# A change to a kernel

A Trainium2 kernel in Tile for eight cores. Each change is traced through the code before it is run; then its result is given, and at the end why.

## The inputs

From the reference program:

~~~python
kernel_name = 'mk_adj_preln_d1_adj_128_a03a24'
_drawn_inputs = setup_float32
def setup_float32(seed: int = 0):
    np.random.seed(seed)
    _w = jnp.asarray
    def _rec_inputs():
        import jax
        import jax.numpy as jnp
        _gk = jax.random.key(0)
        x = -0.000929 + 1 * jax.random.normal(jax.random.fold_in(_gk, 1), (8192, 128), jnp.float32)
        _a = jax.random.bernoulli(jax.random.fold_in(_gk, 2), 0.000976562, (8192, 8192))
        _a = jnp.logical_or(_a, jnp.eye(8192, dtype=bool))
        _af = _a.astype(jnp.float32)
        _af = _af * jax.random.uniform(jax.random.fold_in(_gk, 3), (8192, 8192), jnp.float32, 0.05, 1e+09)
        adj = _af
        return x, adj
    x, adj = _rec_inputs()
    def _L0_gnn_setup():
        import jax, jax.numpy as jnp
        import numpy as np
        N, F_IN, F_OUT, H = (8192, 128, 128, 4)
        NEG = -1000000000.0
        key = jax.random.key(0)
        k1, k2, k3, k4, k5 = jax.random.split(key, 5)
        x = jax.random.normal(k1, (N, F_IN), dtype=jnp.float32)
        edge = jax.random.uniform(k2, (N, N)) < 0.05
        mask = jnp.where(edge, 0.0, NEG).astype(jnp.float32)
        def xavier(k, shape, fan_in, fan_out):
            lim = float(np.sqrt(6.0 / (fan_in + fan_out)))
            return jax.random.uniform(k, shape, minval=-lim, maxval=lim, dtype=jnp.float32)
        W = xavier(k3, (H, F_IN, F_OUT), F_IN, F_OUT)
        a_src = xavier(k4, (H, F_OUT), F_OUT, 1)
        a_tgt = xavier(k5, (H, F_OUT), F_OUT, 1)
        return {'x': x, 'mask': mask, 'W': W, 'a_src': a_src, 'a_tgt': a_tgt}
    _L0_gnn_all = _L0_gnn_setup()
    _L0_gnn_in = {k: v for k, v in _L0_gnn_all.items() if k in ('W', 'a_src', 'a_tgt', )}
    del _L0_gnn_all
    return {
        "x": x,
        "adj": adj,
        "L0_gnn_W": _L0_gnn_in["W"],
        "L0_gnn_a_src": _L0_gnn_in["a_src"],
        "L0_gnn_a_tgt": _L0_gnn_in["a_tgt"],
    }
def setup_float32(seed=0):
    import zlib
    import numpy as np
    out = dict(_drawn_inputs(seed))
    spreads = {}
    factors = {}
    for name, (base, spread) in spreads.items():
        noise = np.random.default_rng([zlib.crc32(name.encode()), seed]).standard_normal(out[name].shape)
        drawn = base * np.exp(spread * noise) if base else spread * noise
        out[name] = jnp.asarray(drawn.astype(out[name].dtype))
    for name, factor in factors.items():
        out[name] = (out[name] * factor).astype(out[name].dtype)
    return out
def setup_inputs():
    return {k: jnp.asarray(v).astype(jnp.bfloat16) for k, v in setup_float32(0).items()}
~~~

## The kernel

This version passes the check below.

~~~python
from contextlib import ExitStack
from concourse import mybir, masks
import concourse.bass as bass
from concourse.kernels.custom_comms.mesh import tile_mesh_allgather_device
dt = mybir.dt
AF = mybir.ActivationFunctionType
ALU = mybir.AluOpType
AX = mybir.AxisListType
GROUPS = [list(range(8))]
NC = 8
RT = 8
H = 4
BW = 112
SW = 64
def input_shard_spec():
    rows = ("core_a", "core_b", "hbm")
    return {"x": (rows, None), "adj": (rows, None)}
SIZES = ((8,) * 8, (16,) * 4, (16,) * 4, (16, 16, 16, 8, 4, 2, 2))
LAG = 6
NMAX = 16
def is_v(h, j):
    return (j * 3) % 10 >= 3
def kernel(tc, ins, outs):
    nc = tc.nc
    f32, bf, f16 = dt.float32, dt.bfloat16, dt.float16
    x, adj = ins["x"], ins["adj"]
    Wd, asd, atd = ins["L0_gnn_W"], ins["L0_gnn_a_src"], ins["L0_gnn_a_tgt"]
    out = outs[0]
    with (
        tc.sbuf_pool(name="const", bufs=1) as cp,
        tc.sbuf_pool(name="work", bufs=2) as wp,
        tc.psum_pool(name="xps", bufs=3) as xp,
        tc.psum_pool(name="accps", bufs=1) as accp,
        ExitStack() as stack,
    ):
        prostack = ExitStack()
        pr = prostack.enter_context(tc.sbuf_pool(name="pro", bufs=1))
        xj = pr.tile([128, RT, 128], bf, name="xj")
        xo = cp.tile([128, RT, 128], bf, name="xo")
        wsb = cp.tile([128, H, 128], bf, name="wsb")
        abc = pr.tile([128, 2 * H, 128], bf, name="abc")
        nc.sync.dma_start(out=xj[:], in_=x[:, :].rearrange("(b p) f -> p b f", p=128))
        nc.scalar.dma_start(out=wsb[:], in_=Wd[:, :, :].rearrange("h f o -> f h o"))
        nc.scalar.dma_start(out=abc[:, 0:H, :], in_=asd[:, :].unsqueeze(0).to_broadcast([128, H, 128]))
        nc.scalar.dma_start(out=abc[:, H:2 * H, :], in_=atd[:, :].unsqueeze(0).to_broadcast([128, H, 128]))
        nc.sync.dma_start(out=xo[:], in_=x[:, :].rearrange("(p b) f -> p b f", p=128))
        adjt = [cp.tile([128, 10, 1024], bf, name=f"adj{k}") for k in range(2)]
        def load_adj(g):
            t = adjt[g % 2]
            c = g % NC
            cols = slice(c * 1024, c * 1024 + 1024)
            for hf in range(2):
                r0 = hf * 512
                nc.sync.dma_start(
                    out=t[0:BW, hf * 5:hf * 5 + 4, :],
                    in_=adj[r0:r0 + 448, cols].rearrange("(b p) j -> p b j", p=BW),
                )
                nc.sync.dma_start(out=t[0:SW, hf * 5 + 4, :], in_=adj[r0 + 448:r0 + 512, cols])
            return t
        idf = pr.tile([128, 128], f32, name="idf")
        idb = cp.tile([128, 128], bf, name="idb")
        idh = cp.tile([128, 128], f16, name="idh")
        ones = pr.tile([128, 128], f32, name="ones")
        masks.make_identity(nc, idf[:])
        nc.vector.tensor_copy(out=idb[:], in_=idf[:])
        nc.vector.tensor_copy(out=idh[:], in_=idf[:])
        nc.vector.memset(ones[:], 1.0)
        onesb = pr.tile([1, 1024], bf, name="onesb")
        nc.vector.memset(onesb[:], 1.0)
        for k in range(2):
            nc.scalar.dma_start(out=adjt[k][BW:BW + 1, :, :], in_=onesb[:].unsqueeze(1).to_broadcast([1, 10, 1024]))
            for q in (4, 9):
                nc.scalar.dma_start(out=adjt[k][SW:SW + 1, q, :], in_=onesb[:])
        aug = cp.tile([128, H, 2, 512], bf, name="aug")
        nc.gpsimd.memset(aug[:], 0.0)
        nc.gpsimd.tensor_copy(
            out=aug[0:BW, :, :, 0:448].rearrange("p h s (b k) -> p (h s) b k", b=4),
            in_=idb[0:BW, 0:BW].unsqueeze(1).unsqueeze(1).to_broadcast([BW, 2 * H, 4, BW]),
        )
        nc.gpsimd.tensor_copy(
            out=aug[0:SW, :, :, 448:512].rearrange("p h s k -> p (h s) k"),
            in_=idb[0:SW, 0:SW].unsqueeze(1).to_broadcast([SW, 2 * H, SW]),
        )
        hpay = cp.tile([128, 1024], bf, name="hpay")
        stpay = cp.tile([128, 64], f32, name="stpay")
        pay0 = hpay[:]
        bst = pr.tile([128, RT, 6], f32, name="bst")
        mv = pr.tile([128, RT, 2], f32, name="mv")
        rstd = pr.tile([128, RT], f32, name="rstd")
        hn = pr.tile([128, RT, 128], bf, name="hn")
        for b in range(RT):
            nc.vector.bn_stats(out=bst[:, b, :], in_=xj[:, b, :])
        for b in range(RT):
            nc.vector.bn_aggr(out=mv[:, b, :], in_=bst[:, b, :])
        nc.vector.tensor_scalar(out=rstd[:], in0=mv[:, :, 1], scalar1=1e-5, scalar2=None, op0=ALU.add)
        nc.scalar.activation(rstd[:], rstd[:], AF.Sqrt)
        nc.vector.reciprocal(out=rstd[:], in_=rstd[:])
        warm = pr.tile([128, 1], f32, name="warm")
        nc.scalar.activation(warm[:], rstd[:, 0:1], AF.Exp, scale=0.0)
        for b in range(RT):
            nc.vector.tensor_scalar(out=hn[:, b, :], in0=xj[:, b, :], scalar1=mv[:, b, 0:1], scalar2=rstd[:, b:b + 1], op0=ALU.subtract, op1=ALU.mult)
        nc.vector.tensor_scalar(out=pay0, in0=hn[:].rearrange("p b f -> p (b f)"), scalar1=0.0, scalar2=None, op0=ALU.max)
        prod = pr.tile([128, H, 128], f32, name="prod")
        wst = pr.tile([128, 2 * H], f32, name="wst")
        wstb = pr.tile([128, 2 * H], bf, name="wstb")
        for k in range(2):
            nc.vector.tensor_tensor(out=prod[:], in0=wsb[:], in1=abc[:, k * H:(k + 1) * H, :], op=ALU.mult)
            nc.vector.tensor_reduce(out=wst[:, k * H:(k + 1) * H], in_=prod[:], op=ALU.add, axis=AX.X)
        nc.vector.tensor_copy(out=wstb[:], in_=wst[:])
        wrep = cp.tile([128, H, 128], bf, name="wrep")
        nc.vector.tensor_copy(out=wrep[:], in_=wst[:, 0:H].unsqueeze(2).to_broadcast([128, H, 128]))
        hT = cp.tile([128, 1024], bf, name="hT")
        hTp = xp.tile([128, 1024], bf, name="X")
        for b in range(RT):
            nc.tensor.transpose(hTp[:, b * 128:b * 128 + 128], pay0[:, b * 128:b * 128 + 128], idb[:])
        nc.vector.tensor_copy(out=hT[:], in_=hTp[:])
        stp = xp.tile([128, RT, 2 * H], f32, name="X")
        for b in range(RT):
            nc.tensor.matmul(stp[:, b, :], hT[:, b * 128:b * 128 + 128], wstb[:], start=(b == 0), stop=True, skip_group_check=True)
        nc.vector.tensor_copy(out=stpay[:], in_=stp[:].rearrange("p b k -> p (b k)"))
        all0 = cp.tile([128, NC, 1024], bf, name="all0")
        allst = cp.tile([128, NC, 64], f32, name="allst")
        tile_mesh_allgather_device(tc, allst[:], stpay[:], "R p f -> S p R f", replica_groups=GROUPS, stream="st")
        tile_mesh_allgather_device(tc, all0[:], hpay[:], "R p f -> S p R f", replica_groups=GROUPS, stream="h")
        s08 = cp.tile([128, H, 1024], f16, name="s08")
        smx = cp.tile([128, H], f32, name="smx")
        def score_row(h):
            sp = xp.tile([128, 1024], f32, name="X")
            for hf in range(2):
                nc.tensor.matmul(sp[:, hf * 512:hf * 512 + 512], wrep[:, h, :], hT[:, hf * 512:hf * 512 + 512])
            srow = wp.tile([1, 2, 512], bf, name="srow")
            nc.vector.tensor_scalar(out=srow[0:1, :, :].rearrange("p s k -> p (s k)"), in0=sp[0:1, :], scalar1=0.2, scalar2=None, op0=ALU.mult)
            nc.scalar.activation(s08[:, h, :], sp[:], AF.Copy, scale=0.8)
            nc.vector.tensor_reduce(out=smx[:, h:h + 1], in_=sp[:], op=ALU.max, axis=AX.X)
            nc.sync.dma_start(out=aug[BW:BW + 1, h, :, 0:448], in_=srow[:, :, 0:448])
            nc.sync.dma_start(out=aug[SW:SW + 1, h, :, 448:512], in_=srow[:, :, 448:512])
        score_row(0)
        NJ = NC * RT
        nthr = cp.tile([128, H, NJ], f32, name="nthr")
        base = cp.tile([128, H, NJ], f32, name="base")
        def thresholds(c0, c1, h):
            n = (c1 - c0) * RT
            js = slice(c0 * RT, c1 * RT)
            tcol = allst[:, c0:c1, :].rearrange("p r (b k) -> p r b k", k=2 * H)[:, :, :, H + h]
            zt = wp.tile([128, NC, RT], f32, name="zt", bufs=1)
            z = zt[:, c0:c1, :]
            nv = nthr[:, h, js].rearrange("p (r b) -> p r b", b=RT)
            bv = base[:, h, js].rearrange("p (r b) -> p r b", b=RT)
            nc.vector.tensor_scalar(out=nv, in0=tcol, scalar1=-0.8, scalar2=None, op0=ALU.mult)
            nc.vector.tensor_scalar(out=z, in0=tcol, scalar1=smx[:, h:h + 1], scalar2=None, op0=ALU.add)
            nc.vector.scalar_tensor_tensor(out=z, in0=z, scalar=0.2, in1=z, op0=ALU.mult, op1=ALU.max)
            nc.vector.tensor_tensor(out=bv, in0=tcol, in1=z, op=ALU.subtract)
        thresholds(0, 1, 0)
        prostack.close()
        wtp = stack.enter_context(tc.sbuf_pool(name="wts", bufs=34, reuse_waits="tile"))
        amax = cp.tile([128, NJ], f32, name="amax")
        racc = cp.tile([128, 1024], f32, name="racc")
        def col_max(g, t):
            c = g % NC
            t1 = wp.tile([128, 4, 1024], bf, name="t1", bufs=1)
            nc.vector.tensor_tensor(out=t1[0:BW], in0=t[0:BW, 0:4, :], in1=t[0:BW, 5:9, :], op=ALU.max)
            nc.vector.tensor_tensor(out=t1[0:BW, 0:2, :], in0=t1[0:BW, 0:2, :], in1=t1[0:BW, 2:4, :], op=ALU.max)
            nc.vector.tensor_tensor(out=t1[0:BW, 0, :], in0=t1[0:BW, 0, :], in1=t1[0:BW, 1, :], op=ALU.max)
            for k in (4, 9):
                nc.vector.tensor_tensor(out=t1[0:SW, 0, :], in0=t1[0:SW, 0, :], in1=t[0:SW, k, :], op=ALU.max)
            tp = xp.tile([128, RT, BW], bf, name="X")
            for b in range(RT):
                nc.tensor.transpose(tp[:, b, :], t1[0:BW, 0, b * 128:b * 128 + 128], idb[0:BW, 0:BW])
            js = slice(c * RT, c * RT + RT)
            nc.vector.tensor_reduce(out=amax[:, js], in_=tp[:], op=ALU.max, axis=AX.X)
        def open_group(h, j0, n):
            js = slice(j0, j0 + n)
            bias = wp.tile([128, NMAX], f32, name="bias")
            pay = wp.tile([128, 2, n], f32, name="pay")
            nc.vector.tensor_tensor(out=bias[:, 0:n], in0=base[:, h, js], in1=amax[:, js], op=ALU.subtract)
            nc.vector.tensor_tensor(out=pay[:, 0, :], in0=amax[:, js], in1=base[:, h, js], op=ALU.subtract)
            return bias, pay
        def tile_y(h, j):
            y = wp.tile([128, 1024], f16, name="y", bufs=3)
            nc.vector.tensor_scalar(out=y[:], in0=s08[:, h, :], scalar1=nthr[:, h, j:j + 1], scalar2=None, op0=ALU.max)
            return y
        def tile_w(h, j, t, q, bias, pay, y):
            jt = j % RT
            w = wtp.tile([128, 1024], bf, name="w")
            X = xp.tile([128, 1024], f32, name="X")
            if y is not None:
                for hf in range(2):
                    nc.tensor.matmul(X[:, hf * 512:hf * 512 + 512], idh[:], y[:, hf * 512:hf * 512 + 512], start=True, stop=True, skip_group_check=True)
            for hf in range(2):
                for b in range(5):
                    k, n = (BW + 1, BW) if b < 4 else (SW + 1, SW)
                    o = hf * 512 + b * BW
                    nc.tensor.matmul(
                        X[:, o:o + n], t[0:k, hf * 5 + b, jt * 128:jt * 128 + 128], aug[0:k, h, hf, b * BW:b * BW + n],
                        start=(y is None and b == 0), stop=True, skip_group_check=True,
                    )
            src = X
            if y is None:
                src = wp.tile([128, 1024], f32, name="xv", bufs=2)
                nc.vector.scalar_tensor_tensor(out=src[:], in0=s08[:, h, :], scalar=nthr[:, h, j:j + 1], in1=X[:], op0=ALU.max, op1=ALU.add)
            nc.scalar.activation(w[:], src[:], AF.Exp, bias=bias[:, q:q + 1], accum_out=pay[:, 1, q:q + 1])
            return w
        def send(n, pay):
            ev = wp.tile([128, NC, 2, n], f32, name="ev")
            tile_mesh_allgather_device(
                tc, ev[:].rearrange("p r k q -> p r (k q)"), pay[:].rearrange("p k a -> p (k a)"),
                "R p f -> S p R f", replica_groups=GROUPS, stream="l",
            )
            return ev
        def receive(j0, n, pay, ev):
            mx = wp.tile([128, NMAX], f32, name="mx")
            d = wp.tile([128, NC + 1, NMAX], f32, name="d")
            el = wp.tile([128, NC, NMAX], f32, name="el")
            lg = wp.tile([128, NMAX], f32, name="lg")
            cc = wp.tile([128, NMAX], f32, name="cc")
            hc = wp.tile([128, NMAX, 128], bf, name="hc")
            nc.vector.tensor_reduce(out=mx[:, 0:n], in_=ev[:, :, 0, :].rearrange("p r q -> p q r"), op=ALU.max, axis=AX.X)
            nc.vector.tensor_tensor(out=d[:, 0:NC, 0:n], in0=ev[:, :, 0, :], in1=mx[:, 0:n].unsqueeze(1).to_broadcast([128, NC, n]), op=ALU.subtract)
            nc.vector.tensor_tensor(out=d[:, NC, 0:n], in0=pay[:, 0, :], in1=mx[:, 0:n], op=ALU.subtract)
            nc.scalar.activation(d[:, :, 0:n], d[:, :, 0:n], AF.Exp)
            nc.vector.tensor_tensor(out=el[:, :, 0:n], in0=d[:, 0:NC, 0:n], in1=ev[:, :, 1, :], op=ALU.mult)
            nc.vector.tensor_reduce(out=lg[:, 0:n], in_=el[:, :, 0:n].rearrange("p r q -> p q r"), op=ALU.add, axis=AX.X)
            nc.vector.reciprocal(out=lg[:, 0:n], in_=lg[:, 0:n])
            nc.vector.tensor_tensor(out=cc[:, 0:n], in0=lg[:, 0:n], in1=d[:, NC, 0:n], op=ALU.mult)
            for q in range(n):
                c, jt = divmod(j0 + q, RT)
                eng = nc.gpsimd if n > 4 else nc.vector
                eng.tensor_scalar(
                    out=hc[:, q, :], in0=all0[:, c, jt * 128:jt * 128 + 128],
                    scalar1=cc[:, q:q + 1], scalar2=1.0, op0=ALU.mult, op1=ALU.mult,
                )
            return hc
        acc = {}
        def main(h, j, hcq, w):
            if h not in acc:
                acc[h] = accp.tile([128, 1024], f32, name="acc")
            for hf in range(2):
                nc.tensor.matmul(
                    acc[h][:, hf * 512:hf * 512 + 512], hcq, w[:, hf * 512:hf * 512 + 512],
                    start=(j == 0), stop=(j == NJ - 1),
                )
        def finish(h):
            z = wp.tile([128, 1024], bf, name="z", bufs=1)
            nc.vector.tensor_copy(out=z[:], in_=acc[h][:])
            v = xp.tile([128, RT, 128], f32, name="X")
            for b in range(RT):
                zb = z[:].rearrange("f (p b) -> f b p", b=RT)
                hb = hT[:].rearrange("f (p b) -> f b p", b=RT)
                nc.tensor.matmul(v[:, b, :], zb[:, b, :], wsb[:, h, :], start=(b % 4 == 0), stop=True, skip_group_check=True)
                nc.tensor.matmul(v[:, b, :], hb[:, b, :], idb[:], start=False, stop=True, skip_group_check=True)
            vf = v[:].rearrange("p b o -> p (b o)")
            mn = wp.tile([128, 1024], f32, name="mn", bufs=1)
            nc.vector.tensor_scalar(out=mn[:], in0=vf, scalar1=0.0, scalar2=None, op0=ALU.min)
            nc.scalar.activation(mn[:], mn[:], AF.Exp)
            if h == 0:
                nc.vector.scalar_tensor_tensor(out=racc[:], in0=vf, scalar=0.0, in1=mn[:], op0=ALU.max, op1=ALU.add)
            else:
                nc.vector.scalar_tensor_tensor(out=mn[:], in0=vf, scalar=0.0, in1=mn[:], op0=ALU.max, op1=ALU.add)
                nc.vector.tensor_tensor(out=racc[:], in0=racc[:], in1=mn[:], op=ALU.add)
        groups = []
        for h in range(H):
            j0 = 0
            for n in SIZES[h]:
                groups.append((h, j0, n))
                j0 += n
        order = [(h, j) for h in range(H) for j in range(NJ)]
        at = {0: load_adj(0), 1: load_adj(1)}
        col_max(0, at[0])
        todo = []
        pend = None
        ys = {}
        def want_y(k):
            if k < len(order) and not is_v(*order[k]):
                ys[k] = tile_y(*order[k])
        for k in range(2):
            want_y(k)
        k = 0
        for gi, (h, j0, n) in enumerate(groups):
            bias, pay = open_group(h, j0, n)
            ws = []
            for q in range(n):
                j = j0 + q
                g = h * NC + j // RT
                lag = min(LAG, n - 1)
                if pend is not None and q == lag:
                    ph, pj, pn, ppay, pev, pws = pend
                    hc = receive(pj, pn, ppay, pev)
                    todo += [(ph, pj + i, hc[:, i, :], pws[i]) for i in range(pn)]
                    pend = None
                want_y(k + 2)
                ws.append(tile_w(h, j, at[g], q, bias, pay, ys.pop(k, None)))
                for _ in range(-(-len(todo) // (n - q)) if q >= lag else 0):
                    main(*todo.pop(0))
                if j % RT == RT - 1 and g + 2 < H * NC:
                    at[g + 2] = load_adj(g + 2)
                if j % RT == 3 and h == 0 and g + 1 < NC:
                    if g == 0:
                        thresholds(1, NC, 0)
                    col_max(g + 1, at[g + 1])
                if h + 1 < H and j == 40:
                    score_row(h + 1)
                    thresholds(0, NC, h + 1)
                k += 1
            if h > 0 and j0 == 0:
                finish(h - 1)
            pend = (h, j0, n, pay, send(n, pay), ws)
        ph, pj, pn, ppay, pev, pws = pend
        hc = receive(pj, pn, ppay, pev)
        for i in range(pn):
            main(ph, pj + i, hc[:, i, :], pws[i])
        finish(H - 1)
        stack.close()
        fp = stack.enter_context(tc.sbuf_pool(name="finp", bufs=1, reuse_waits="tile"))
        res = cp.tile([128, 1024], bf, name="res")
        nc.vector.tensor_scalar(out=racc[:], in0=racc[:], scalar1=0.25, scalar2=-1.0, op0=ALU.mult, op1=ALU.add)
        nc.vector.tensor_tensor(out=res[:], in0=racc[:], in1=xo[:].rearrange("p b f -> p (b f)"), op=ALU.add)
        fin = fp.tile([128, NC, 1024], bf, name="fin")
        tile_mesh_allgather_device(tc, fin[:], res[:], "R p f -> S p R f", replica_groups=GROUPS)
        nc.sync.dma_start(out=out[:, :].rearrange("(r p b) f -> p r (b f)", r=NC, p=128), in_=fin[:])
~~~

## The check

Each version is built for the chip and then run in the instruction-level simulator with its race detector on. The run must end, and the outputs must be finite and agree with the reference within bounds. A version can fail by a data race, a semaphore race, a deadlock, NaN or inf, wrong values, a read of memory that it has not written, or a refusal by the build. The simulator fills memory that was never written with NaN and refuses most reads of bytes that still belong to an earlier tile. Tile gives a tile its slot at its first write; tiles of one tag take their slots in the order in which the code first writes them, while other ready work may be reordered; a deadlock over slots is found when the kernel is built.

## Change 1, to the kernel above

~~~diff
--- before.py
+++ after.py
@@ -15,11 +15,14 @@
 def input_shard_spec():
     rows = ("core_a", "core_b", "hbm")
     return {"x": (rows, None), "adj": (rows, None)}
-SIZES = ((8,) * 8, (16,) * 4, (16,) * 4, (16, 16, 16, 8, 4, 2, 2))
-LAG = 6
+SIZES = ((8,) * 8, (16,) * 4, (16,) * 4, (16, 16, 16, 8, 4, 4))
+SEND = 3
+RECV = 8
 NMAX = 16
-def is_v(h, j):
-    return (j * 3) % 10 >= 3
+BIG = 6.0e4
+KINDS = ("PQVQPQVQVQPQVQQV", "VPVVVQVPVVVVVPVV")
+def kind(h, j):
+    return KINDS[min(h, 1)][j % 16]
 def kernel(tc, ins, outs):
     nc = tc.nc
     f32, bf, f16 = dt.float32, dt.bfloat16, dt.float16
@@ -122,16 +125,17 @@
         allst = cp.tile([128, NC, 64], f32, name="allst")
         tile_mesh_allgather_device(tc, allst[:], stpay[:], "R p f -> S p R f", replica_groups=GROUPS, stream="st")
         tile_mesh_allgather_device(tc, all0[:], hpay[:], "R p f -> S p R f", replica_groups=GROUPS, stream="h")
-        s08 = cp.tile([128, H, 1024], f16, name="s08")
+        s08 = {}
         smx = cp.tile([128, H], f32, name="smx")
         def score_row(h):
             sp = xp.tile([128, 1024], f32, name="X")
             for hf in range(2):
                 nc.tensor.matmul(sp[:, hf * 512:hf * 512 + 512], wrep[:, h, :], hT[:, hf * 512:hf * 512 + 512])
+            s08[h] = wp.tile([128, 1024], f16, name="s08")
             srow = wp.tile([1, 2, 512], bf, name="srow")
-            nc.vector.tensor_scalar(out=srow[0:1, :, :].rearrange("p s k -> p (s k)"), in0=sp[0:1, :], scalar1=0.2, scalar2=None, op0=ALU.mult)
-            nc.scalar.activation(s08[:, h, :], sp[:], AF.Copy, scale=0.8)
+            nc.scalar.activation(srow[0:1, :, :].rearrange("p s k -> p (s k)"), sp[0:1, :], AF.Copy, scale=0.2)
             nc.vector.tensor_reduce(out=smx[:, h:h + 1], in_=sp[:], op=ALU.max, axis=AX.X)
+            nc.vector.tensor_scalar(out=s08[h][:], in0=sp[:], scalar1=0.8, scalar2=BIG, op0=ALU.mult, op1=ALU.min)
             nc.sync.dma_start(out=aug[BW:BW + 1, h, :, 0:448], in_=srow[:, :, 0:448])
             nc.sync.dma_start(out=aug[SW:SW + 1, h, :, 448:512], in_=srow[:, :, 448:512])
         score_row(0)
@@ -146,42 +150,49 @@
             z = zt[:, c0:c1, :]
             nv = nthr[:, h, js].rearrange("p (r b) -> p r b", b=RT)
             bv = base[:, h, js].rearrange("p (r b) -> p r b", b=RT)
-            nc.vector.tensor_scalar(out=nv, in0=tcol, scalar1=-0.8, scalar2=None, op0=ALU.mult)
+            nc.vector.tensor_scalar(out=nv, in0=tcol, scalar1=-0.8, scalar2=BIG, op0=ALU.mult, op1=ALU.min)
+            nc.vector.tensor_scalar(out=nv, in0=nv, scalar1=-BIG, scalar2=None, op0=ALU.max)
             nc.vector.tensor_scalar(out=z, in0=tcol, scalar1=smx[:, h:h + 1], scalar2=None, op0=ALU.add)
             nc.vector.scalar_tensor_tensor(out=z, in0=z, scalar=0.2, in1=z, op0=ALU.mult, op1=ALU.max)
             nc.vector.tensor_tensor(out=bv, in0=tcol, in1=z, op=ALU.subtract)
         thresholds(0, 1, 0)
         prostack.close()
-        wtp = stack.enter_context(tc.sbuf_pool(name="wts", bufs=34, reuse_waits="tile"))
+        wtp = stack.enter_context(tc.sbuf_pool(name="wts", bufs=29, reuse_waits="tile"))
         amax = cp.tile([128, NJ], f32, name="amax")
         racc = cp.tile([128, 1024], f32, name="racc")
         def col_max(g, t):
             c = g % NC
             t1 = wp.tile([128, 4, 1024], bf, name="t1", bufs=1)
-            nc.vector.tensor_tensor(out=t1[0:BW], in0=t[0:BW, 0:4, :], in1=t[0:BW, 5:9, :], op=ALU.max)
-            nc.vector.tensor_tensor(out=t1[0:BW, 0:2, :], in0=t1[0:BW, 0:2, :], in1=t1[0:BW, 2:4, :], op=ALU.max)
-            nc.vector.tensor_tensor(out=t1[0:BW, 0, :], in0=t1[0:BW, 0, :], in1=t1[0:BW, 1, :], op=ALU.max)
-            for k in (4, 9):
-                nc.vector.tensor_tensor(out=t1[0:SW, 0, :], in0=t1[0:SW, 0, :], in1=t[0:SW, k, :], op=ALU.max)
-            tp = xp.tile([128, RT, BW], bf, name="X")
-            for b in range(RT):
-                nc.tensor.transpose(tp[:, b, :], t1[0:BW, 0, b * 128:b * 128 + 128], idb[0:BW, 0:BW])
+            def fold(o, i0, i1):
+                return lambda: nc.vector.tensor_tensor(out=o, in0=i0, in1=i1, op=ALU.max)
+            yield fold(t1[0:BW, 0:2, :], t[0:BW, 0:2, :], t[0:BW, 2:4, :])
+            yield fold(t1[0:BW, 2:4, :], t[0:BW, 5:7, :], t[0:BW, 7:9, :])
+            yield fold(t1[0:BW, 0:2, :], t1[0:BW, 0:2, :], t1[0:BW, 2:4, :])
+            yield fold(t1[0:BW, 0, :], t1[0:BW, 0, :], t1[0:BW, 1, :])
+            yield fold(t1[0:SW, 0, :], t1[0:SW, 0, :], t[0:SW, 4, :])
+            yield fold(t1[0:SW, 0, :], t1[0:SW, 0, :], t[0:SW, 9, :])
+            tp = []
+            def flip():
+                tp.append(xp.tile([128, RT, BW], bf, name="X"))
+                for b in range(RT):
+                    nc.tensor.transpose(tp[0][:, b, :], t1[0:BW, 0, b * 128:b * 128 + 128], idb[0:BW, 0:BW])
+            yield flip
             js = slice(c * RT, c * RT + RT)
-            nc.vector.tensor_reduce(out=amax[:, js], in_=tp[:], op=ALU.max, axis=AX.X)
+            yield lambda: nc.vector.tensor_reduce(out=amax[:, js], in_=tp[0][:], op=ALU.max, axis=AX.X)
         def open_group(h, j0, n):
             js = slice(j0, j0 + n)
-            bias = wp.tile([128, NMAX], f32, name="bias")
-            pay = wp.tile([128, 2, n], f32, name="pay")
+            bias = wp.tile([128, NMAX], f32, name="bias", bufs=4)
+            pay = wp.tile([128, 2, n], f32, name="pay", bufs=4)
             nc.vector.tensor_tensor(out=bias[:, 0:n], in0=base[:, h, js], in1=amax[:, js], op=ALU.subtract)
             nc.vector.tensor_tensor(out=pay[:, 0, :], in0=amax[:, js], in1=base[:, h, js], op=ALU.subtract)
             return bias, pay
         def tile_y(h, j):
-            y = wp.tile([128, 1024], f16, name="y", bufs=3)
-            nc.vector.tensor_scalar(out=y[:], in0=s08[:, h, :], scalar1=nthr[:, h, j:j + 1], scalar2=None, op0=ALU.max)
+            y = wp.tile([128, 1024], f16, name="y", bufs=6)
+            eng = nc.vector if kind(h, j) == "Q" else nc.gpsimd
+            eng.tensor_scalar(out=y[:], in0=s08[h][:], scalar1=nthr[:, h, j:j + 1], scalar2=None, op0=ALU.max)
             return y
-        def tile_w(h, j, t, q, bias, pay, y):
+        def fill(h, j, t, y):
             jt = j % RT
-            w = wtp.tile([128, 1024], bf, name="w")
             X = xp.tile([128, 1024], f32, name="X")
             if y is not None:
                 for hf in range(2):
@@ -194,41 +205,46 @@
                         X[:, o:o + n], t[0:k, hf * 5 + b, jt * 128:jt * 128 + 128], aug[0:k, h, hf, b * BW:b * BW + n],
                         start=(y is None and b == 0), stop=True, skip_group_check=True,
                     )
+            return X
+        def weigh(h, j, X, y, bias, pay, q):
+            kd = kind(h, j)
+            w = wtp.tile([128, 1024], bf, name="w")
             src = X
-            if y is None:
-                src = wp.tile([128, 1024], f32, name="xv", bufs=2)
-                nc.vector.scalar_tensor_tensor(out=src[:], in0=s08[:, h, :], scalar=nthr[:, h, j:j + 1], in1=X[:], op0=ALU.max, op1=ALU.add)
+            if kd == "V":
+                src = wp.tile([128, 1024], f32, name="xv", bufs=3)
+                nc.vector.scalar_tensor_tensor(out=src[:], in0=s08[h][:], scalar=nthr[:, h, j:j + 1], in1=X[:], op0=ALU.max, op1=ALU.add)
             nc.scalar.activation(w[:], src[:], AF.Exp, bias=bias[:, q:q + 1], accum_out=pay[:, 1, q:q + 1])
             return w
         def send(n, pay):
-            ev = wp.tile([128, NC, 2, n], f32, name="ev")
+            ev = wp.tile([128, NC, 2, n], f32, name="ev", bufs=4)
             tile_mesh_allgather_device(
                 tc, ev[:].rearrange("p r k q -> p r (k q)"), pay[:].rearrange("p k a -> p (k a)"),
                 "R p f -> S p R f", replica_groups=GROUPS, stream="l",
             )
             return ev
-        def receive(j0, n, pay, ev):
+        def receive(n, pay, ev):
             mx = wp.tile([128, NMAX], f32, name="mx")
             d = wp.tile([128, NC + 1, NMAX], f32, name="d")
             el = wp.tile([128, NC, NMAX], f32, name="el")
             lg = wp.tile([128, NMAX], f32, name="lg")
-            cc = wp.tile([128, NMAX], f32, name="cc")
-            hc = wp.tile([128, NMAX, 128], bf, name="hc")
+            cc = wp.tile([128, NMAX], f32, name="cc", bufs=4)
             nc.vector.tensor_reduce(out=mx[:, 0:n], in_=ev[:, :, 0, :].rearrange("p r q -> p q r"), op=ALU.max, axis=AX.X)
             nc.vector.tensor_tensor(out=d[:, 0:NC, 0:n], in0=ev[:, :, 0, :], in1=mx[:, 0:n].unsqueeze(1).to_broadcast([128, NC, n]), op=ALU.subtract)
             nc.vector.tensor_tensor(out=d[:, NC, 0:n], in0=pay[:, 0, :], in1=mx[:, 0:n], op=ALU.subtract)
             nc.scalar.activation(d[:, :, 0:n], d[:, :, 0:n], AF.Exp)
-            nc.vector.tensor_tensor(out=el[:, :, 0:n], in0=d[:, 0:NC, 0:n], in1=ev[:, :, 1, :], op=ALU.mult)
-            nc.vector.tensor_reduce(out=lg[:, 0:n], in_=el[:, :, 0:n].rearrange("p r q -> p q r"), op=ALU.add, axis=AX.X)
-            nc.vector.reciprocal(out=lg[:, 0:n], in_=lg[:, 0:n])
-            nc.vector.tensor_tensor(out=cc[:, 0:n], in0=lg[:, 0:n], in1=d[:, NC, 0:n], op=ALU.mult)
-            for q in range(n):
-                c, jt = divmod(j0 + q, RT)
-                eng = nc.gpsimd if n > 4 else nc.vector
-                eng.tensor_scalar(
-                    out=hc[:, q, :], in0=all0[:, c, jt * 128:jt * 128 + 128],
-                    scalar1=cc[:, q:q + 1], scalar2=1.0, op0=ALU.mult, op1=ALU.mult,
-                )
+            def rest():
+                nc.vector.tensor_tensor(out=el[:, :, 0:n], in0=d[:, 0:NC, 0:n], in1=ev[:, :, 1, :], op=ALU.mult)
+                nc.vector.tensor_reduce(out=lg[:, 0:n], in_=el[:, :, 0:n].rearrange("p r q -> p q r"), op=ALU.add, axis=AX.X)
+                nc.vector.reciprocal(out=lg[:, 0:n], in_=lg[:, 0:n])
+                nc.vector.tensor_tensor(out=cc[:, 0:n], in0=lg[:, 0:n], in1=d[:, NC, 0:n], op=ALU.mult)
+            return cc, rest
+        def scale(eng, j, cc, q):
+            c, jt = divmod(j, RT)
+            hc = wp.tile([128, 128], bf, name="hc", bufs=8)
+            eng.tensor_scalar(
+                out=hc[:], in0=all0[:, c, jt * 128:jt * 128 + 128],
+                scalar1=cc[:, q:q + 1], scalar2=1.0, op0=ALU.mult, op1=ALU.mult,
+            )
             return hc
         acc = {}
         def main(h, j, hcq, w):
@@ -236,7 +252,7 @@
                 acc[h] = accp.tile([128, 1024], f32, name="acc")
             for hf in range(2):
                 nc.tensor.matmul(
-                    acc[h][:, hf * 512:hf * 512 + 512], hcq, w[:, hf * 512:hf * 512 + 512],
+                    acc[h][:, hf * 512:hf * 512 + 512], hcq[:], w[:, hf * 512:hf * 512 + 512],
                     start=(j == 0), stop=(j == NJ - 1),
                 )
         def finish(h):
@@ -265,50 +281,79 @@
                 j0 += n
         order = [(h, j) for h in range(H) for j in range(NJ)]
         at = {0: load_adj(0), 1: load_adj(1)}
-        col_max(0, at[0])
-        todo = []
-        pend = None
+        for op in col_max(0, at[0]):
+            op()
+        thresholds(1, NC, 0)
         ys = {}
         def want_y(k):
-            if k < len(order) and not is_v(*order[k]):
+            if k < len(order) and kind(*order[k]) != "V":
                 ys[k] = tile_y(*order[k])
-        for k in range(2):
-            want_y(k)
-        k = 0
+        gof, first = {}, {}
         for gi, (h, j0, n) in enumerate(groups):
-            bias, pay = open_group(h, j0, n)
-            ws = []
+            first[len(gof)] = gi
             for q in range(n):
-                j = j0 + q
+                gof[len(gof)] = (gi, q)
+        events = {}
+        def when(k, f):
+            events.setdefault(k, []).append(f)
+        opened, todo, bg = {}, [], []
+        K = len(order)
+        def end_group(gi, k):
+            h, j0, n = groups[gi]
+            bias, pay, ws = opened[gi]
+            got = {}
+            def do_send():
+                got["ev"] = send(n, pay)
+            def do_receive():
+                got["cc"], got["rest"] = receive(n, pay, got["ev"])
+            def do_rest():
+                got["rest"]()
+                todo.extend((h, j0 + i, got["cc"], i, ws[i]) for i in range(n))
+            last = gi == len(groups) - 1
+            when(k + (0 if last else SEND), do_send)
+            when(k + RECV, do_receive)
+            when(k + RECV + 2, do_rest)
+        def drain(n, eng):
+            for _ in range(min(n, len(todo))):
+                h, j, cc, q, w = todo.pop(0)
+                main(h, j, scale(eng, j, cc, q), w)
+                if j == NJ - 1:
+                    if h < H - 1:
+                        finish(h)
+        with tc.manual_schedule(engines={mybir.EngineType.PE, mybir.EngineType.DVE, mybir.EngineType.Activation}):
+            for k in range(5):
+                want_y(k)
+            for k, (h, j) in enumerate(order):
+                gi, q = gof[k]
                 g = h * NC + j // RT
-                lag = min(LAG, n - 1)
-                if pend is not None and q == lag:
-                    ph, pj, pn, ppay, pev, pws = pend
-                    hc = receive(pj, pn, ppay, pev)
-                    todo += [(ph, pj + i, hc[:, i, :], pws[i]) for i in range(pn)]
-                    pend = None
-                want_y(k + 2)
-                ws.append(tile_w(h, j, at[g], q, bias, pay, ys.pop(k, None)))
-                for _ in range(-(-len(todo) // (n - q)) if q >= lag else 0):
-                    main(*todo.pop(0))
+                if k in first:
+                    _, j0, n = groups[first[k]]
+                    opened[gi] = open_group(h, j0, n) + ([],)
+                bias, pay, ws = opened[gi]
+                if h == 0 and j % RT == 3 and g + 1 < NC:
+                    bg += list(col_max(g + 1, at[g + 1]))
+                if h + 1 < H and j == 40:
+                    bg.append(lambda h=h: score_row(h + 1))
+                    bg.append(lambda h=h: thresholds(0, NC, h + 1))
+                want_y(k + 5)
+                for _ in range(2):
+                    if bg:
+                        bg.pop(0)()
+                y = ys.pop(k, None)
+                X = fill(h, j, at[g], y if kind(h, j) != "V" else None)
+                ws.append(weigh(h, j, X, y, bias, pay, q))
+                if q == groups[gi][2] - 1:
+                    end_group(gi, k)
                 if j % RT == RT - 1 and g + 2 < H * NC:
                     at[g + 2] = load_adj(g + 2)
-                if j % RT == 3 and h == 0 and g + 1 < NC:
-                    if g == 0:
-                        thresholds(1, NC, 0)
-                    col_max(g + 1, at[g + 1])
-                if h + 1 < H and j == 40:
-                    score_row(h + 1)
-                    thresholds(0, NC, h + 1)
-                k += 1
-            if h > 0 and j0 == 0:
-                finish(h - 1)
-            pend = (h, j0, n, pay, send(n, pay), ws)
-        ph, pj, pn, ppay, pev, pws = pend
-        hc = receive(pj, pn, ppay, pev)
-        for i in range(pn):
-            main(ph, pj + i, hc[:, i, :], pws[i])
-        finish(H - 1)
+                for f in events.pop(k, []):
+                    f()
+                drain(1 if len(todo) <= 17 else 2, nc.gpsimd)
+            for kk in sorted(events):
+                for f in events[kk]:
+                    f()
+            drain(len(todo), nc.vector)
+            finish(H - 1)
         stack.close()
         fp = stack.enter_context(tc.sbuf_pool(name="finp", bufs=1, reuse_waits="tile"))
         res = cp.tile([128, 1024], bf, name="res")
~~~

### Trace

1. The diff in order.
- Constants: last head's sizes become (16,16,16,8,4,4); `SEND=3`, `RECV=8`, `BIG`; `kind` replaces `is_v`.
- `s08` turns from one const tile into two `wp` slots per tag; `srow` moves to ScalarE and the 0.8 scaling to VectorE.
- `thresholds` clamps `nthr` to ±6e4.
- `wts` goes from 34 to 29 slots; `col_max` becomes a generator of closures.
- `bias`, `pay`, `ev`, `cc` get 4 slots, `y` 6, `xv` 3, `hc` 8 small ones.
- `tile_w` splits into `fill` and `weigh`; `receive` splits into a head and `rest`; `scale` makes one `hc` per tile.
- The main loop becomes event driven inside `tc.manual_schedule` for PE, DVE and Activation.

2. Index tables. The last sizes sum to 16+16+16+8+4+4 = 64, so `order` and `gof` both hold 256 entries. `first[len(gof)] = gi` is set before the inner loop, so its keys are each group's first k: 0, 8, ..., 64, 80, .... Both `KINDS` strings have 16 characters, so `j % 16` stays inside them.

3. Are `w` slots enough at 29, with ScalarE in fixed order? A 16-group ending at step e reaches `todo` at e+10. By then 16+10 = 26 `w` tiles have been written and none of that group consumed. Then `drain(1 ...)` takes one per step over e+10 to e+25, and the next group arrives at e+26. Through e+26, 42 are written and 16 consumed: 26 again. In head 0 the peak is 8+10 = 18. At the last step of head 3, 64 are written and 32+7 = 39 consumed, leaving 25. The peak of 26 fits 29.

4. `cc` at the end. The group ending at j=47 gets `rest` at 57 and seven drains by 63, leaving nine. After the loop, remaining events run at 65, 67, 69, 71 and 73, and only then comes `drain(len(todo), nc.vector)`. So the `cc` tiles of the groups ending at 47, 55, 59 and 63 are all alive: four, with `bufs=4`. The group ending at 31 drained over steps 41 to 56, so its slot is free. Does a fifth writer appear? No, the 4,4 tail ends there; the count is exact and closes.

5. `pay`, `bias`, `ev`, `d`. At j=60 the live `pay` tiles are those opened at 48, 56 and 60, since the one opened at 32 was last read by the receive at 55. The `ev` tiles of the groups ending at 47, 55, 59 and 63 number four at most. `d` lives from receive to `rest`, two steps apart, while receives are at least four apart, so two slots hold.

6. Several gathers on stream "l". At the tail the sends fall at 58, 62 and 63, while the receive of the first falls at 63, so gathers overlap in issue where the earlier loop received before sending again. Could one wait be met by another gather's increments? The Trainium skill's DMA page warns that two DMAs in flight sharing one semaphore can satisfy a wait early. Each send has its own `pay` and `ev` slot, so the data do not overlap. The helper's semaphores are in lines left out; no printed line shows a shared wait, so this stays a residual risk.

7. `y` slots. `want_y(k + 5)` runs before `fill(k)`, so at most y(k) to y(k+5) are alive: six for `bufs=6`. A seventh writer needs a tile read by `fill(k-1)` or earlier, already ahead in PE order. The GpSimd form reads `s08` and a [P,1] fp32 scalar and writes SBUF f16; no PSUM is touched. The VectorE form is likewise SBUF only.

8. `s08` and the next head. `score_row(h+1)` is appended at j=40 and popped the same step, with `bg` empty: head 0's `col_max` put in at j=35 has eight operations, two per step, finished at 38. `want_y` first needs head h+1 at j=60. `score_row(h+1)` takes the slot of head h-1, whose readers ended long before. `nthr` and `base` come from `thresholds` in the same pair.

9. `amax`. `col_max(g+1)` enters at j%8 == 3 and its reduction runs at j%8 == 6; `open_group` for the next eight columns reads it two steps later. `at[g+1]` exists then: `load_adj(2)` is issued at j=7, and `col_max(2)` starts at j=11. The folds: `t1[0:2]` gets blocks 0-3, `t1[2:4]` gets blocks 5-8, both written before the third fold reads them; blocks 4 and 9 join on 64 partitions only, matching what was loaded.

10. PSUM. `X` is 4 KiB, two banks, three slots: six; `acc` takes two; eight in all. For kind V, `start=(y is None and b == 0)` clears each half's own bank, and later blocks overwrite disjoint columns whose bits are clear. With a y, the 512-wide identity matmul starts the bank and the rest add. The Trainium skill's PSUM page gives exactly this accumulate-or-overwrite rule. The flip/reduce pair pops in one step, so `tp` does not hold a slot across steps.

11. Deadlock in fixed order? `fill(k)` needs `weigh(k-3)`, earlier on DVE and ACT. `main` needs `hc` from GpSimd (VectorE in the last drain), which needs `cc` from an earlier `rest`, and a slot from a `main` eight back. `finish(h)` is called immediately after the `main` with j=63, before `main(h+1, 0)` takes the single `acc` slot; its `v` needs an `X` whose `weigh` is already issued. Every edge points backwards in program order, so no cycle forms.

12. Space. Changes in KiB: s08 -8+4, y +6, xv +4, ev +2, small tiles under +1, hc -6, wts -10. The net is below zero. Clamping at 6e4 stays under f16's maximum and does not bind at these score sizes. VectorE's min and max with immediates are ordinary forms.

13. Weighing. No certain fault was met. The tightest places are `cc` at exactly four slots, closed by the 4,4 tail, and `y` at exactly six, closed by `fill(k-1)` preceding. The riskiest new access is the overlapped gathers into `ev`, closed on the data side by `bufs=4`. A pass is the forecast, with a semaphore race in the unprinted helper as the chief doubt.

Verdict before the run: it passes the check (chance of passing: 77 in 100).

### Result

The version passed the check.

## Why change 1 passed

A near version deadlocked:

~~~text
concourse.bass_interp.DeadlockException: Deadlock detected!
Tile pay_5991 (needed by I-5993, InstTensorTensor from kernel.py::187) is waiting for a slot of tag 'pay' (without tag= or offset=, a tile's tag is its name) of pool 'work' (bufs=2); all of that tag's slots are held by pay_5722, pay_5898.
Tile X_6058 (needed by I-6059, InstMatmult from kernel.py::204) is waiting for a slot of tag 'X' (without tag= or offset=, a tile's tag is its name) of pool 'xps' (bufs=3); all of that tag's slots are held by X_5994, X_6013, X_6032.
[cut]
~~~

From that version to this one:

~~~diff
--- before.py
+++ after.py
@@ -182,6 +182,6 @@
         def open_group(h, j0, n):
             js = slice(j0, j0 + n)
-            bias = wp.tile([128, NMAX], f32, name="bias")
-            pay = wp.tile([128, 2, n], f32, name="pay")
+            bias = wp.tile([128, NMAX], f32, name="bias", bufs=4)
+            pay = wp.tile([128, 2, n], f32, name="pay", bufs=4)
             nc.vector.tensor_tensor(out=bias[:, 0:n], in0=base[:, h, js], in1=amax[:, js], op=ALU.subtract)
             nc.vector.tensor_tensor(out=pay[:, 0, :], in0=amax[:, js], in1=base[:, h, js], op=ALU.subtract)
@@ -217,5 +217,5 @@
             return w
         def send(n, pay):
-            ev = wp.tile([128, NC, 2, n], f32, name="ev")
+            ev = wp.tile([128, NC, 2, n], f32, name="ev", bufs=4)
             tile_mesh_allgather_device(
                 tc, ev[:].rearrange("p r k q -> p r (k q)"), pay[:].rearrange("p k a -> p (k a)"),
@@ -228,5 +228,5 @@
             el = wp.tile([128, NC, NMAX], f32, name="el")
             lg = wp.tile([128, NMAX], f32, name="lg")
-            cc = wp.tile([128, NMAX], f32, name="cc")
+            cc = wp.tile([128, NMAX], f32, name="cc", bufs=4)
             nc.vector.tensor_reduce(out=mx[:, 0:n], in_=ev[:, :, 0, :].rearrange("p r q -> p q r"), op=ALU.max, axis=AX.X)
             nc.vector.tensor_tensor(out=d[:, 0:NC, 0:n], in0=ev[:, :, 0, :], in1=mx[:, 0:n].unsqueeze(1).to_broadcast([128, NC, n]), op=ALU.subtract)
@@ -312,6 +312,6 @@
             last = gi == len(groups) - 1
             when(k + (0 if last else SEND), do_send)
-            when(k + (0 if last else RECV), do_receive)
-            when(k + (0 if last else RECV + 2), do_rest)
+            when(k + RECV, do_receive)
+            when(k + RECV + 2, do_rest)
         def drain(n, eng):
             for _ in range(min(n, len(todo))):
~~~

The tightest place is the last head's tail, sized 16, 8, 4, 4. With `RECV = 8`, the group opened at j=48 ends at 55 and its `pay` is read by the receive at 63. The group opened at 56 ends at 59 and is received at 67. `open_group` at j=60 therefore writes a third live `pay`. Inside `tc.manual_schedule` DVE keeps program order, so those receives stand behind that write.

With the default two slots, the write waits for receives that can never issue. The near version shows this: `pay_5991`, needed by `InstTensorTensor`, waits for a slot, both slots held by `pay_5722` and `pay_5898` (likely the groups opened at 60, 48 and 56). The three `X` slots are then likely held by tiles 60 to 62, whose `weigh` is stuck behind it, so `X_6058` waits too.

`name="pay", bufs=4` gives the third tile a slot. `cc` needs all four of its slots: the groups ending at 47, 55, 59 and 63 run `rest` before `drain(len(todo), nc.vector)`. Two `cc` slots alone were not run.

The deciding rule, that a slot wait in fixed engine order must not need later work on the same engine, comes from the code and the message. The build stopped there, so nothing reached a chip.

The trace in hindsight. The forecast was right. Step 5 decided it: it counted the three live `pay` tiles, "opened at 48, 56 and 60", and step 4 counted four `cc`.

Step 5 is loose on `ev`, though its bound holds: "47, 55, 59 and 63 number four at most". The `rest` of 47 runs at 57, before the send at 58, so at most three are live.

Step 13 is false in "`y` at exactly six": kind V takes no `y`, and any six consecutive kinds include a V, so in the written order at most five are live.

Step 6 rested on the left-out gather helper; the pass settles its semaphore doubt for the simulator only. Step 12's "does not bind at these score sizes" was asserted without a computed bound.

To carry over. When receives are delayed past later group openings under a manual engine order, count each tag's live tiles at the shortest groups of the tail and compare with its `bufs`.
